# A change to a kernel

A Trainium2 kernel in Tile for eight cores. Each change is traced through the code before it is run; then its result is given, and at the end why.

## The inputs

From the reference program:

~~~python
kernel_name = 'mk_seq_postln_d1_jaxref_r4_f1e456'
_drawn_inputs = setup_float32
def setup_float32(seed: int=0):
    np.random.seed(seed)
    _w = jnp.asarray
    def _L0_attn_setup():
        import jax, jax.numpy as jnp
        import numpy as np
        HIDDEN = 256
        HEADS = 16
        key = jax.random.key(0)
        ks = jax.random.split(key, 7)
        s = 1.0 / np.sqrt(HIDDEN)
        return {'x': jax.random.normal(ks[0], (4, 1024, HIDDEN), dtype=jnp.float32), 'Wq': jax.random.uniform(ks[1], (HIDDEN, HIDDEN), jnp.float32, -s, s), 'bq': jax.random.uniform(ks[2], (HIDDEN,), jnp.float32, -s, s), 'Wk': jax.random.uniform(ks[3], (HIDDEN, HIDDEN), jnp.float32, -s, s), 'bk': jax.random.uniform(ks[4], (HIDDEN,), jnp.float32, -s, s), 'Wv': jax.random.uniform(ks[5], (HIDDEN, HIDDEN), jnp.float32, -s, s), 'bv': jax.random.uniform(ks[6], (HIDDEN,), jnp.float32, -s, s)}
    _L0_attn_in = _L0_attn_setup()
    def _L0_ffn_setup():
        import jax, jax.numpy as jnp
        import numpy as np
        BLOCK = 16
        _GRID = jnp.array([0.0, 0.5, 1.0, 1.5, 2.0, 3.0, 4.0, 6.0], dtype=jnp.float32)
        _MID = jnp.array([0.25, 0.75, 1.25, 1.75, 2.5, 3.5, 5.0], dtype=jnp.float32)
        def fp4_quant_dequant(x):
            shape = x.shape
            xb = x.reshape(shape[:-1] + (shape[-1] // BLOCK, BLOCK))
            scale = jnp.max(jnp.abs(xb), axis=-1, keepdims=True) / 6.0
            scale = jnp.maximum(scale, jnp.float32(1e-12))
            xn = xb / scale
            idx = jnp.searchsorted(_MID, jnp.abs(xn))
            q = _GRID[idx] * jnp.sign(xn) * scale
            return q.reshape(shape)
        def fp4_linear(x, w):
            xq = fp4_quant_dequant(x)
            wq = fp4_quant_dequant(w)
            return jnp.einsum('bsk,nk->bsn', xq, wq)
        key = jax.random.key(0)
        k1, k2, k3, k4 = jax.random.split(key, 4)
        H, I = (256, 704)
        x = jax.random.normal(k1, (4, 1024, H), dtype=jnp.float32)
        w_gate = jax.random.normal(k2, (I, H), dtype=jnp.float32) * 0.02
        w_up = jax.random.normal(k3, (I, H), dtype=jnp.float32) * 0.02
        w_down = jax.random.normal(k4, (H, I), dtype=jnp.float32) * 0.02
        return {'x': x, 'w_gate': w_gate, 'w_up': w_up, 'w_down': w_down}
    _L0_ffn_in = _L0_ffn_setup()
    _d = {'L0_attn_x': _L0_attn_in['x'], 'L0_attn_Wq': _L0_attn_in['Wq'], 'L0_attn_bq': _L0_attn_in['bq'], 'L0_attn_Wk': _L0_attn_in['Wk'], 'L0_attn_bk': _L0_attn_in['bk'], 'L0_attn_Wv': _L0_attn_in['Wv'], 'L0_attn_bv': _L0_attn_in['bv'], 'L0_ffn_w_gate': _L0_ffn_in['w_gate'], 'L0_ffn_w_up': _L0_ffn_in['w_up'], 'L0_ffn_w_down': _L0_ffn_in['w_down']}
    _x0 = _d['L0_attn_x']
    _d['L0_attn_x'] = jax.random.normal(jax.random.fold_in(jax.random.key(0), 1), (8, 512, 256), dtype=_x0.dtype)
    del _x0
    return _d
def setup_float32(seed=0):
    import zlib
    import numpy as np
    out = dict(_drawn_inputs(seed))
    spreads = {}
    factors = {}
    for name, (base, spread) in spreads.items():
        noise = np.random.default_rng([zlib.crc32(name.encode()), seed]).standard_normal(out[name].shape)
        drawn = base * np.exp(spread * noise) if base else spread * noise
        out[name] = jnp.asarray(drawn.astype(out[name].dtype))
    for name, factor in factors.items():
        out[name] = (out[name] * factor).astype(out[name].dtype)
    return out
def setup_inputs():
    return {k: jnp.asarray(v).astype(jnp.bfloat16) for k, v in setup_float32(0).items()}
~~~

## The kernel

This version passes the check below.

~~~python
import math
import concourse.bass as bass
from concourse import mybir
from concourse.masks import make_identity
BF = mybir.dt.bfloat16
F32 = mybir.dt.float32
I16 = mybir.dt.int16
ALU = mybir.AluOpType
ACT = mybir.ActivationFunctionType
AX = mybir.AxisListType
PSUM = bass.MemoryType.PSUM
E = mybir.EngineType
PE, DVE, ACTE, POOL = E.PE, E.DVE, E.Activation, E.Pool
CORES = [list(range(8))]
def input_shard_spec():
    return {
        "L0_attn_x": (("core_a", "core_b", "hbm"), None, None),
        "L0_ffn_w_gate": (("core_a", "core_b", "hbm"), None),
        "L0_ffn_w_up": (("core_a", "core_b", "hbm"), None),
        "L0_ffn_w_down": (("core_a", "core_b", "hbm"), None),
    }
def kernel(tc, ins, outs):
    nc = tc.nc
    out = outs[0]
    x = ins["L0_attn_x"]
    wq, wk, wv = ins["L0_attn_Wq"], ins["L0_attn_Wk"], ins["L0_attn_Wv"]
    bq, bv = ins["L0_attn_bq"], ins["L0_attn_bv"]
    wg, wu, wd = ins["L0_ffn_w_gate"], ins["L0_ffn_w_up"], ins["L0_ffn_w_down"]
    V, S, G, T, SY = nc.vector, nc.scalar, nc.gpsimd, nc.tensor, nc.sync
    with nc.allow_low_precision("bf16 activations"), \
            tc.manual_schedule(engines={PE, DVE, ACTE, POOL}), \
            tc.tile_pool(name="sb", bufs=1) as sb, \
            tc.tile_pool(name="wk", bufs=2) as wkp, \
            tc.tile_pool(name="ps", bufs=4, space=PSUM) as psp:
        def psB(shape, dt, name):
            return psp.tile(shape, dt, name=name, tag="B")
        def psA(shape, dt, name):
            return psp.tile(shape, dt, name=name, tag="A", bufs=2)
        xs = sb.tile([128, 4, 256], BF, name="xs")
        wqs = sb.tile([128, 2, 256], BF, name="wqs")
        wks = sb.tile([128, 2, 256], BF, name="wks")
        wvs = sb.tile([128, 2, 256], BF, name="wvs")
        W = sb.tile([128, 608], BF, name="W")
        bqv = sb.tile([128, 2, 2], BF, name="bqv")
        warm = sb.tile([128, 512], BF, name="warm")
        V.memset(warm[:], 0.0)
        V.memset(W[:, 256:608], 0.0)
        SY.dma_start(out=xs[:], in_=x[0].rearrange("(t p) d -> p t d", p=128))
        SY.dma_start(out=wqs[:], in_=wq.rearrange("(c p) d -> p c d", p=128))
        SY.dma_start(out=wks[:], in_=wk.rearrange("(c p) d -> p c d", p=128))
        SY.dma_start(out=W[0:88, 0:256], in_=wg[:, :])
        SY.dma_start(out=W[88:128, 0:256], in_=wu[0:40, :])
        SY.dma_start(out=W[0:48, 256:512], in_=wu[40:88, :])
        for s in range(2):
            SY.dma_start(out=W[64 + 32 * s:96 + 32 * s, 256:608], in_=wd[:, 352 * s:352 * s + 352])
        SY.dma_start(out=bqv[:, 0, :], in_=bq.rearrange("(c p) -> p c", p=128))
        SY.dma_start(out=wvs[:], in_=wv.rearrange("(c p) d -> p c d", p=128))
        SY.dma_start(out=bqv[:, 1, :], in_=bv.rearrange("(c p) -> p c", p=128))
        S.preload_act_table_set("natural_log_exp_and_others")
        ident = sb.tile([128, 128], BF, name="ident")
        make_identity(nc, ident[:])
        eps = sb.tile([128, 1], F32, name="eps")
        V.memset(eps[:], 1e-5)
        ones = sb.tile([1, 128], BF, name="ones")
        V.memset(ones[:], 1.0)
        bmask = sb.tile([128, 4, 32], BF, name="bmask")
        V.memset(bmask[:], 0.0)
        for j in range(4):
            V.memset(bmask[32 * j:32 * j + 32, j, :], 1.0)
        cen = sb.tile([128, 2, 256], BF, name="cen")
        G.memset(cen[:], -1.0 / 256.0)
        for c in range(2):
            G.tensor_scalar(cen[:, c, 128 * c:128 * c + 128], ident[:], 1.0, -1.0 / 256.0, ALU.mult, ALU.add)
        mine = sb.tile([128, 544], BF, name="mine")
        G.memset(mine[:, 352:544], 0.0)
        pwm = psA([128, 512], F32, "pwm")
        for _ in range(6):
            T.matmul(pwm[:], warm[:, 0:128], warm[:], start=True, stop=True)
        xT = sb.tile([128, 2, 512], BF, name="xT")
        pxT = [psB([128, 512], BF, f"pxT{c}") for c in range(2)]
        for c in range(2):
            for t in range(4):
                T.transpose(pxT[c][:, 128 * t:128 * t + 128], xs[:, t, 128 * c:128 * c + 128], ident[:])
        S.copy(xT[:, 0, :], pxT[0][:])
        V.tensor_copy(xT[:, 1, :], pxT[1][:])
        As = sb.tile([128, 2, 256], BF, name="As")
        pA = psB([128, 2, 256], F32, "pA")
        for c in range(2):
            for e in range(2):
                T.matmul(pA[:, c, :], wqs[:, e, 128 * c:128 * c + 128], wks[:, e, :], start=(e == 0), stop=(e == 1))
        S.copy(As[:, 0, :], pA[:, 0, :])
        V.tensor_copy(As[:, 1, :], pA[:, 1, :])
        pT = psA([128, 2, 512], F32, "pT")
        for c in range(2):
            for k in range(2):
                T.matmul(pT[:, c, :], As[:, k, 128 * c:128 * c + 128], xT[:, k, :], start=(k == 0), stop=(k == 1))
        us = sb.tile([128, 2], F32, name="us")
        pu = psB([128, 2], F32, "pu")
        for c in range(2):
            for e in range(2):
                T.matmul(pu[:, c:c + 1], wks[:, e, 128 * c:128 * c + 128], bqv[:, 0, e:e + 1], start=(e == 0), stop=(e == 1))
        V.tensor_copy(us[:], pu[:])
        Ts = sb.tile([128, 2, 512], BF, name="Ts")
        S.activation(Ts[:, 0, :], pT[:, 0, :], ACT.Identity, bias=us[:, 0:1])
        V.tensor_scalar(Ts[:, 1, :], pT[:, 1, :], us[:, 1:2], None, ALU.add)
        pS = psB([128, 4, 32], F32, "pS")
        for t in range(4):
            for j in range(4):
                r = 128 * t + 32 * j
                for c in range(2):
                    T.matmul(pS[32 * j:32 * j + 32, t, :], Ts[:, c, r:r + 32], xT[:, c, r:r + 32],
                             start=(c == 0), stop=(c == 1), tile_position=(0, 32 * j))
        wvT = sb.tile([128, 2, 256], BF, name="wvT")
        pW = psA([128, 2, 256], F32, "pW")
        for c in range(2):
            for e in range(2):
                T.matmul(pW[:, c, :], wvs[:, e, 128 * c:128 * c + 128], cen[:, e, :], start=(e == 0), stop=(e == 1))
        pb = psB([1, 256], F32, "pb")
        for e in range(2):
            T.matmul(pb[:], bqv[:, 1, e:e + 1], cen[:, e, :], start=(e == 0), stop=(e == 1))
        S.copy(wvT[:], pW[:])
        bvc = sb.tile([1, 256], BF, name="bvc")
        S.copy(bvc[:], pb[:])
        def b3(ap, shape):
            return ap.unsqueeze(2).broadcast_to(shape)
        smax = sb.tile([128, 4], F32, name="smax")
        V.tensor_reduce(smax[:], pS[:], AX.X, ALU.max)
        amW = sb.tile([128, 38], F32, name="amW")
        sd = sb.tile([128, 4, 32], F32, name="sd")
        V.tensor_tensor(sd[:], pS[:], b3(smax[:], [128, 4, 32]), ALU.subtract)
        V.tensor_reduce(amW[:], W[:].rearrange("p (k e) -> p k e", e=16), AX.X, ALU.max, apply_absolute_value=True)
        pe = sb.tile([128, 4, 32], F32, name="pe")
        S.activation(pe[:], sd[:], ACT.Exp)
        ssum = sb.tile([128, 4], F32, name="ssum")
        V.tensor_reduce(ssum[:], pe[:], AX.X, ALU.add)
        sW = sb.tile([128, 38, 2], BF, name="sW")
        V.tensor_scalar(sW[:], b3(amW[:], [128, 38, 2]), 1.0 / 3.0, 2e-12, ALU.mult, ALU.max)
        V.reciprocal(ssum[:], ssum[:])
        rW = sb.tile([128, 38], F32, name="rW")
        V.reciprocal(rW[:], sW[:, :, 0])
        pn = sb.tile([128, 4, 32], BF, name="pn")
        V.tensor_tensor(pn[:], pe[:], b3(ssum[:], [128, 4, 32]), ALU.mult)
        vW = sb.tile([128, 8, 76], BF, name="vW")
        pnT = sb.tile([128, 4, 32], BF, name="pnT")
        V.transpose(pnT[:], pn[:])
        V.tensor_tensor(vW[:].rearrange("p e (k h) -> p e k h", h=2), W[:].rearrange("p (k h e) -> p e k h", h=2, e=8),
                        rW[:].unsqueeze(1).unsqueeze(3).broadcast_to([128, 8, 38, 2]), ALU.mult)
        pt = sb.tile([128, 4, 4, 32], BF, name="pt")
        V.tensor_tensor(pt[:], pnT[:].unsqueeze(2).broadcast_to([128, 4, 4, 32]),
                        bmask[:].unsqueeze(1).broadcast_to([128, 4, 4, 32]), ALU.mult)
        mW = sb.tile([128, 8, 76], I16, name="mW")
        def magic(m, v):
            V.tensor_scalar(m, v.bitcast(I16), 0x7FFF, None, ALU.bitwise_and)
            V.tensor_scalar(m, m.bitcast(BF), 0.75, 64.0, ALU.max, ALU.mult)
        magic(mW[:], vW[:])
        V.tensor_tensor(vW[:], vW[:], mW[:], ALU.add)
        V.tensor_tensor(vW[:], vW[:], mW[:], ALU.subtract)
        qA = sb.tile([128, 8, 32], BF, name="qA")
        qB = sb.tile([128, 8, 44], BF, name="qB")
        sWf = sW[:].rearrange("p k h -> p (k h)")
        V.tensor_tensor(qA[:], vW[:, :, 0:32], sWf[:, 0:32].unsqueeze(1).broadcast_to([128, 8, 32]), ALU.mult)
        qU = sb.tile([48, 8, 32], BF, name="qU")
        V.tensor_tensor(qU[:], vW[0:48, :, 32:64], sWf[0:48, 32:64].unsqueeze(1).broadcast_to([48, 8, 32]), ALU.mult)
        V.tensor_tensor(qB[64:128], vW[64:128, :, 32:76], sWf[64:128, 32:76].unsqueeze(1).broadcast_to([64, 8, 44]), ALU.mult)
        Vs = sb.tile([128, 4, 256], BF, name="Vs")
        for h in range(2):
            pV = psA([128, 2, 256], F32, "pV")
            for i in range(2):
                t = 2 * h + i
                for c in range(2):
                    T.matmul(pV[:, i, :], xT[:, c, 128 * t:128 * t + 128], wvT[:, c, :], start=(c == 0), stop=False)
                T.matmul(pV[:, i, :], ones[:], bvc[:], start=False, stop=True)
            S.copy(Vs[:, 2 * h:2 * h + 2, :], pV[:])
        pY = [psB([128, 2, 256], F32, f"pY{h}") for h in range(2)]
        for h in range(2):
            for i in range(2):
                t = 2 * h + i
                for c in range(2):
                    T.matmul(pY[h][:, i, :], xT[:, c, 128 * t:128 * t + 128], cen[:, c, :], start=(c == 0), stop=False)
                T.matmul(pY[h][:, i, :], pt[:, t].rearrange("p j r -> p (j r)"), Vs[:, t, :], start=False, stop=True)
        pG = psA([128, 2, 176], BF, "pG")
        for c in range(2):
            T.transpose(pG[:, c, 0:128], qA[:, 4 * c:4 * c + 4, :].rearrange("p e k -> p (e k)"), ident[:])
            T.transpose(pG[:, c, 128:176], qU[:, 4 * c:4 * c + 4, :].rearrange("p e k -> p (e k)"), ident[:48, :48])
        V.tensor_copy(mine[:, 0:352].rearrange("p (x e b) -> p x e b", x=4, e=8),
                      pG[:].rearrange("p c (w b e) -> p (c w) e b", w=2, e=8))
        pD = psA([128, 3, 64], BF, "pD")
        qBf = qB[64:128].rearrange("p e b -> p (e b)")
        for ch in range(3):
            n = 128 if ch < 2 else 96
            T.transpose(pD[:n, ch, :], qBf[:, 128 * ch:128 * ch + n], ident[64:128, 64:128])
        V.tensor_copy(mine[:, 352:480], pD[:, 0:2, :].rearrange("p a f -> p (a f)"))
        V.tensor_copy(mine[:96, 480:544], pD[:96, 2, :])
        every = sb.tile([128, 8, 544], BF, name="every")
        with tc.collective(replica_groups=CORES, shared_outs=[every[:]], sems=1) as cc:
            (recv,) = cc.sems
            inc = cc.remote_dma_broadcast_einops(every[:], mine[:], remote_sem=recv, repeat="R p f -> S p R f")
            cc.wait_inc(recv, inc, acquire=[every[:]])
        x1 = sb.tile([128, 4, 8, 32], BF, name="x1")
        xq = sb.tile([128, 4, 8, 32], BF, name="xq")
        xqT = sb.tile([128, 2, 512], BF, name="xqT")
        for h in range(2):
            ssq = wkp.tile([128, 2], F32, name="ssq")
            for i in range(2):
                junk = wkp.tile([128, 256], BF, name="junk")
                S.activation(junk[:], pY[h][:, i, :], ACT.Square, accum_out=ssq[:, i:i + 1])
            am = wkp.tile([128, 2, 16], F32, name="amx")
            V.tensor_reduce(am[:], pY[h][:].rearrange("p t (kb e) -> p t kb e", e=16), AX.X, ALU.max, apply_absolute_value=True)
            rstd = wkp.tile([128, 2], F32, name="rstd")
            S.activation(rstd[:], ssq[:], ACT.Ln, scale=1.0 / 256.0, bias=eps[:])
            S.activation(rstd[:], rstd[:], ACT.Exp, scale=-0.5)
            for i in range(2):
                t = 2 * h + i
                S.activation(x1[:, t].rearrange("p e (k h) -> p e k h", h=2),
                             pY[h][:, i, :].rearrange("p (k h e) -> p e k h", e=8, h=2),
                             ACT.Identity, scale=rstd[:, i:i + 1])
            V.tensor_tensor(am[:], am[:], b3(rstd[:], [128, 2, 16]), ALU.mult)
            s = wkp.tile([128, 2, 32], BF, name="sx")
            s2 = s[:].rearrange("p t (k h) -> p (t k) h", h=2)
            V.tensor_scalar(s2, b3(am[:].rearrange("p t k -> p (t k)"), [128, 32, 2]), 1.0 / 3.0, 2e-12, ALU.mult, ALU.max)
            rr = wkp.tile([128, 32], F32, name="rrx")
            V.reciprocal(rr[:], s2[:, :, 0])
            r = wkp.tile([128, 2, 32], BF, name="rx")
            V.tensor_copy(r[:].rearrange("p t (k h) -> p (t k) h", h=2), b3(rr[:], [128, 32, 2]))
            v = wkp.tile([128, 2, 8, 32], BF, name="vx")
            m = wkp.tile([128, 2, 8, 32], I16, name="mx")
            V.tensor_tensor(v[:], x1[:, 2 * h:2 * h + 2], b3(r[:], [128, 2, 8, 32]), ALU.mult)
            magic(m[:], v[:])
            V.tensor_tensor(v[:], v[:], m[:], ALU.add)
            V.tensor_tensor(v[:], v[:], m[:], ALU.subtract)
            V.tensor_tensor(xq[:, 2 * h:2 * h + 2], v[:], b3(s[:], [128, 2, 8, 32]), ALU.mult)
            pq = psB([128, 2, 256], BF, "pq")
            for i in range(2):
                xf = xq[:, 2 * h + i].rearrange("p e k -> p (e k)")
                for c in range(2):
                    T.transpose(pq[:, c, 128 * i:128 * i + 128], xf[:, 128 * c:128 * c + 128], ident[:])
            if h == 0:
                evac0 = pq
            else:
                S.copy(xqT[:, :, 0:256], evac0[:])
                S.preload_act_table_set("silu_and_others")
                S.copy(xqT[:, :, 256:512], pq[:])
        sg, up, hhs = {}, {}, {}
        def gateup(t):
            for w, store in ((0, sg), (1, up)):
                p = psA([128, 2, 512], F32, "pgu")
                for s in range(2):
                    for c in range(2):
                        o = c * 176 + w * 88
                        T.matmul(p[:, s, 0:352], xqT[:, c, 128 * t:128 * t + 128],
                                 every[:, 4 * s:4 * s + 4, o:o + 88].rearrange("p r (e b) -> p e r b", e=8),
                                 start=(c == 0), stop=(c == 1))
                dst = sb.tile([128, 2, 352], BF, name=f"gu{t}{w}")
                if w == 0:
                    S.activation(dst[:], p[:, :, 0:352], ACT.Silu)
                else:
                    S.copy(dst[:], p[:, :, 0:352])
                store[t] = dst
        SH = [128, 2, 8, 44]
        st8 = {}
        def qa(t, mag):
            hh = wkp.tile(SH, BF, name="hh")
            V.tensor_tensor(hh[:].rearrange("p s e b -> p s (e b)"), sg[t][:], up[t][:], ALU.mult)
            am = wkp.tile([128, 2, 22], F32, name="amh")
            V.tensor_reduce(am[:], hh[:].rearrange("p s e (b h) -> p s b h e", h=2), AX.XY, ALU.max, apply_absolute_value=True)
            s = wkp.tile([128, 2, 44], BF, name="sh")
            s2 = s[:].rearrange("p s (b h) -> p (s b) h", h=2)
            V.tensor_scalar(s2, b3(am[:].rearrange("p s b -> p (s b)"), [128, 44, 2]), 1.0 / 3.0, 2e-12, ALU.mult, ALU.max)
            rr = wkp.tile([128, 44], F32, name="rrh")
            V.reciprocal(rr[:], s2[:, :, 0])
            r = wkp.tile([128, 2, 44], BF, name="rh")
            V.tensor_copy(r[:].rearrange("p s (b h) -> p (s b) h", h=2), b3(rr[:], [128, 44, 2]))
            v = wkp.tile(SH, BF, name="vh")
            m = wkp.tile(SH, I16, name="mh")
            V.tensor_tensor(v[:], hh[:], b3(r[:], SH), ALU.mult)
            if mag == "act":
                sq = wkp.tile(SH, BF, name="sqh")
                S.activation(sq[:], v[:], ACT.Square, scale=math.sqrt(64.0 / 3.0))
                G.tensor_scalar(m[:], sq[:], 128.0 / 3.0, 1.0, ALU.add, ALU.mult)
            else:
                magic(m[:], v[:])
            st8[t] = (v, m, s)
        def qb(t, eng):
            v, m, s = st8[t]
            V.tensor_tensor(v[:], v[:], m[:], ALU.add)
            V.tensor_tensor(v[:], v[:], m[:], ALU.subtract)
            hq = wkp.tile(SH, BF, name="hq")
            eng.tensor_tensor(hq[:], v[:], b3(s[:], SH), ALU.mult)
            hhs[t] = hq
        hTs, p2s, mvs = {}, {}, {}
        def ht(t, eng1):
            pH = psB([128, 2, 3, 128], BF, "pH")
            for s in range(2):
                hf = hhs[t][:, s].rearrange("p e b -> p (e b)")
                for ch in range(3):
                    n = 128 if ch < 2 else 96
                    T.transpose(pH[:n, s, ch, :], hf[:, 128 * ch:128 * ch + n], ident[:])
            hT = wkp.tile([128, 2, 3, 128], BF, name="hT")
            if eng1 is S:
                S.copy(hT[:, :, 0:2, :], pH[:, :, 0:2, :])
                S.copy(hT[:96, :, 2, :], pH[:96, :, 2, :])
            else:
                V.tensor_copy(hT[:, 0, 0:2, :], pH[:, 0, 0:2, :])
                S.copy(hT[:, 1, 0:2, :], pH[:, 1, 0:2, :])
                V.tensor_copy(hT[:96, 0, 2, :], pH[:96, 0, 2, :])
                S.copy(hT[:96, 1, 2, :], pH[:96, 1, 2, :])
            hTs[t] = hT
        def down(t):
            p2 = psB([128, 256], F32, "p2")
            T.matmul(p2[:], ident[:], x1[:, t].rearrange("p e k -> p k e"), start=True, stop=False)
            for s in range(2):
                for ch in range(3):
                    n = 128 if ch < 2 else 96
                    o = 352 + ch * 64 + s * 32
                    T.matmul(p2[:], hTs[t][:n, s, ch, :], every[:n, :, o:o + 32], start=False, stop=(s == 1 and ch == 2))
            p2s[t] = p2
        def stats(t):
            st = wkp.tile([128, 6], F32, name="st2")
            V.bn_stats(st[:], p2s[t][:])
            mv = wkp.tile([128, 2], F32, name="mv2", bufs=4)
            V.bn_aggr(mv[:], st[:])
            mvs[t] = mv
        rsts = {}
        def rs(t):
            rstd = wkp.tile([128, 1], F32, name="rstd2", bufs=4)
            S.activation(rstd[:], mvs[t][:, 1:2], ACT.Ln, bias=eps[:])
            S.activation(rstd[:], rstd[:], ACT.Exp, scale=-0.5)
            rsts[t] = rstd
        def send(t):
            ob = wkp.tile([128, 256], BF, name="ob", bufs=4)
            V.tensor_scalar(ob[:], p2s[t][:], mvs[t][:, 0:1], rsts[t][:, 0:1], ALU.subtract, ALU.mult)
            ga = sb.tile([128, 8, 256], BF, name=f"gath{t}")
            with tc.collective(replica_groups=CORES, shared_outs=[ga[:]], sems=1) as cc:
                (recv,) = cc.sems
                inc = cc.remote_dma_broadcast_einops(ga[:], ob[:], remote_sem=recv, repeat="R p f -> S p R f")
                cc.wait_inc(recv, inc, acquire=[ga[:]])
            SY.dma_start(out=out.rearrange("b (t p) d -> t p b d", p=128)[t], in_=ga[:])
        gateup(0)
        gateup(1)
        qa(0, "act")
        gateup(2)
        qa(1, "act")
        qb(0, G)
        gateup(3)
        S.preload_act_table_set("natural_log_exp_and_others")
        ht(0, S)
        down(0)
        qa(2, "act")
        qb(1, G)
        stats(0)
        rs(0)
        ht(1, S)
        down(1)
        qa(3, "dve")
        send(0)
        qb(2, G)
        stats(1)
        rs(1)
        qb(3, V)
        send(1)
        ht(2, S)
        down(2)
        ht(3, V)
        down(3)
        stats(2)
        rs(2)
        send(2)
        stats(3)
        rs(3)
        send(3)
~~~

## The check

Each version is built for the chip and then run in the instruction-level simulator with its race detector on. The run must end, and the outputs must be finite and agree with the reference within bounds. A version can fail by a data race, a semaphore race, a deadlock, NaN or inf, wrong values, a read of memory that it has not written, or a refusal by the build. The simulator fills memory that was never written with NaN and refuses most reads of bytes that still belong to an earlier tile. Tile gives a tile its slot at its first write; tiles of one tag take their slots in the order in which the code first writes them, while other ready work may be reordered; a deadlock over slots is found when the kernel is built. The race detector takes semaphore waits and drains, with what follows from them, as order. Queue order serves between TensorE's matmuls and transposes, except in the row-tile case below; on another engine it does not order a compute instruction's write after an earlier compute instruction's read, whatever the distance. It also counts as data races, when nothing orders them, two engines on one PSUM bank and 32-partition quadrant, reads included; two matmuls from different row tiles of one tiling mode into one bank and quadrant; and two Pool instructions in which different Q7 cores both read or both write the same 16 partitions, the cores being counted from each operand's start partition. A wait on an engine's compute instruction covers its earlier compute instructions. Most reads of SBUF or PSUM bytes last written under another tensor's name are refused, padding included.

## Change 1, to the kernel above

~~~diff
--- before.py
+++ after.py
@@ -48,12 +48,12 @@
         SY.dma_start(out=xs[:], in_=x[0].rearrange("(t p) d -> p t d", p=128))
         SY.dma_start(out=wqs[:], in_=wq.rearrange("(c p) d -> p c d", p=128))
         SY.dma_start(out=wks[:], in_=wk.rearrange("(c p) d -> p c d", p=128))
+        SY.dma_start(out=bqv[:, 0, :], in_=bq.rearrange("(c p) -> p c", p=128))
         SY.dma_start(out=W[0:88, 0:256], in_=wg[:, :])
         SY.dma_start(out=W[88:128, 0:256], in_=wu[0:40, :])
         SY.dma_start(out=W[0:48, 256:512], in_=wu[40:88, :])
         for s in range(2):
             SY.dma_start(out=W[64 + 32 * s:96 + 32 * s, 256:608], in_=wd[:, 352 * s:352 * s + 352])
-        SY.dma_start(out=bqv[:, 0, :], in_=bq.rearrange("(c p) -> p c", p=128))
         SY.dma_start(out=wvs[:], in_=wv.rearrange("(c p) d -> p c d", p=128))
         SY.dma_start(out=bqv[:, 1, :], in_=bv.rearrange("(c p) -> p c", p=128))
         S.preload_act_table_set("natural_log_exp_and_others")
@@ -74,172 +74,222 @@
         mine = sb.tile([128, 544], BF, name="mine")
         G.memset(mine[:, 352:544], 0.0)
         pwm = psA([128, 512], F32, "pwm")
-        for _ in range(6):
-            T.matmul(pwm[:], warm[:, 0:128], warm[:], start=True, stop=True)
-        xT = sb.tile([128, 2, 512], BF, name="xT")
+        def fill(n, w=512):
+            for _ in range(n):
+                T.matmul(pwm[:, 0:w], warm[:, 0:128], warm[:, 0:w], start=True, stop=True)
+        fill(5)
+        def b3(ap, shape):
+            return ap.unsqueeze(2).broadcast_to(shape)
+        def magic_bits(m, v):
+            V.tensor_scalar(m, v.bitcast(I16), 0x7FFF, None, ALU.bitwise_and)
+        def magic_scale(m):
+            V.tensor_scalar(m, m.bitcast(BF), 0.75, 64.0, ALU.max, ALU.mult)
+        xT = [sb.tile([128, 512], BF, name=f"xT{c}") for c in range(2)]
         pxT = [psB([128, 512], BF, f"pxT{c}") for c in range(2)]
         for c in range(2):
             for t in range(4):
                 T.transpose(pxT[c][:, 128 * t:128 * t + 128], xs[:, t, 128 * c:128 * c + 128], ident[:])
-        S.copy(xT[:, 0, :], pxT[0][:])
-        V.tensor_copy(xT[:, 1, :], pxT[1][:])
-        As = sb.tile([128, 2, 256], BF, name="As")
-        pA = psB([128, 2, 256], F32, "pA")
+        S.copy(xT[0][:], pxT[0][:])
+        V.tensor_copy(xT[1][:], pxT[1][:])
+        As = [sb.tile([128, 256], BF, name=f"As{c}") for c in range(2)]
+        pA = [psB([128, 256], F32, f"pA{c}") for c in range(2)]
         for c in range(2):
             for e in range(2):
-                T.matmul(pA[:, c, :], wqs[:, e, 128 * c:128 * c + 128], wks[:, e, :], start=(e == 0), stop=(e == 1))
-        S.copy(As[:, 0, :], pA[:, 0, :])
-        V.tensor_copy(As[:, 1, :], pA[:, 1, :])
-        pT = psA([128, 2, 512], F32, "pT")
-        for c in range(2):
-            for k in range(2):
-                T.matmul(pT[:, c, :], As[:, k, 128 * c:128 * c + 128], xT[:, k, :], start=(k == 0), stop=(k == 1))
+                T.matmul(pA[c][:], wqs[:, e, 128 * c:128 * c + 128], wks[:, e, :], start=(e == 0), stop=(e == 1))
+        S.copy(As[0][:], pA[0][:])
+        V.tensor_copy(As[1][:], pA[1][:])
         us = sb.tile([128, 2], F32, name="us")
         pu = psB([128, 2], F32, "pu")
         for c in range(2):
             for e in range(2):
                 T.matmul(pu[:, c:c + 1], wks[:, e, 128 * c:128 * c + 128], bqv[:, 0, e:e + 1], start=(e == 0), stop=(e == 1))
-        V.tensor_copy(us[:], pu[:])
-        Ts = sb.tile([128, 2, 512], BF, name="Ts")
-        S.activation(Ts[:, 0, :], pT[:, 0, :], ACT.Identity, bias=us[:, 0:1])
-        V.tensor_scalar(Ts[:, 1, :], pT[:, 1, :], us[:, 1:2], None, ALU.add)
+        S.copy(us[:], pu[:])
+        pT = [psB([128, 512], F32, f"pT{c}") for c in range(2)]
+        for c in range(2):
+            for k in range(2):
+                T.matmul(pT[c][:], As[k][:, 128 * c:128 * c + 128], xT[k][:], start=(k == 0), stop=(k == 1))
+        amW = sb.tile([128, 38], F32, name="amW")
+        V.tensor_reduce(amW[:], W[:].rearrange("p (k e) -> p k e", e=16), AX.X, ALU.max, apply_absolute_value=True)
+        Ts = [sb.tile([128, 512], BF, name=f"Ts{c}") for c in range(2)]
+        S.activation(Ts[0][:], pT[0][:], ACT.Identity, bias=us[:, 0:1])
+        V.tensor_scalar(Ts[1][:], pT[1][:], us[:, 1:2], None, ALU.add)
+        pY = [psA([128, 2, 256], F32, f"pY{h}") for h in range(2)]
+        def resid(h):
+            for i in range(2):
+                t = 2 * h + i
+                for c in range(2):
+                    T.matmul(pY[h][:, i, :], xT[c][:, 128 * t:128 * t + 128], cen[:, c, :],
+                             start=(c == 0), stop=False, skip_group_check=True)
+        wvT = sb.tile([128, 2, 256], BF, name="wvT")
+        pW = psB([128, 2, 256], F32, "pW")
+        for c in range(2):
+            for e in range(2):
+                T.matmul(pW[:, c, :], wvs[:, e, 128 * c:128 * c + 128], cen[:, e, :], start=(e == 0), stop=(e == 1))
+        S.copy(wvT[:], pW[:])
         pS = psB([128, 4, 32], F32, "pS")
         for t in range(4):
             for j in range(4):
                 r = 128 * t + 32 * j
                 for c in range(2):
-                    T.matmul(pS[32 * j:32 * j + 32, t, :], Ts[:, c, r:r + 32], xT[:, c, r:r + 32],
+                    T.matmul(pS[32 * j:32 * j + 32, t, :], Ts[c][:, r:r + 32], xT[c][:, r:r + 32],
                              start=(c == 0), stop=(c == 1), tile_position=(0, 32 * j))
-        wvT = sb.tile([128, 2, 256], BF, name="wvT")
-        pW = psA([128, 2, 256], F32, "pW")
-        for c in range(2):
-            for e in range(2):
-                T.matmul(pW[:, c, :], wvs[:, e, 128 * c:128 * c + 128], cen[:, e, :], start=(e == 0), stop=(e == 1))
         pb = psB([1, 256], F32, "pb")
         for e in range(2):
             T.matmul(pb[:], bqv[:, 1, e:e + 1], cen[:, e, :], start=(e == 0), stop=(e == 1))
-        S.copy(wvT[:], pW[:])
         bvc = sb.tile([1, 256], BF, name="bvc")
         S.copy(bvc[:], pb[:])
-        def b3(ap, shape):
-            return ap.unsqueeze(2).broadcast_to(shape)
+        Vs = sb.tile([128, 4, 256], BF, name="Vs")
+        pVs = []
+        for h in range(2):
+            pV = psB([128, 2, 256], F32, "pV")
+            for i in range(2):
+                t = 2 * h + i
+                for c in range(2):
+                    T.matmul(pV[:, i, :], xT[c][:, 128 * t:128 * t + 128], wvT[:, c, :], start=(c == 0), stop=False)
+                T.matmul(pV[:, i, :], ones[:], bvc[:], start=False, stop=True)
+            pVs.append(pV)
+            resid(h)
+        sW = sb.tile([128, 38, 2], BF, name="sW")
+        V.tensor_scalar(sW[:], b3(amW[:], [128, 38, 2]), 1.0 / 3.0, 2e-12, ALU.mult, ALU.max)
+        rW = sb.tile([128, 38], F32, name="rW")
+        V.reciprocal(rW[:], sW[:, :, 0])
         smax = sb.tile([128, 4], F32, name="smax")
         V.tensor_reduce(smax[:], pS[:], AX.X, ALU.max)
-        amW = sb.tile([128, 38], F32, name="amW")
         sd = sb.tile([128, 4, 32], F32, name="sd")
         V.tensor_tensor(sd[:], pS[:], b3(smax[:], [128, 4, 32]), ALU.subtract)
-        V.tensor_reduce(amW[:], W[:].rearrange("p (k e) -> p k e", e=16), AX.X, ALU.max, apply_absolute_value=True)
         pe = sb.tile([128, 4, 32], F32, name="pe")
         S.activation(pe[:], sd[:], ACT.Exp)
+        vW = sb.tile([128, 8, 76], BF, name="vW")
+        V.tensor_tensor(vW[:].rearrange("p e (k h) -> p e k h", h=2), W[:].rearrange("p (k h e) -> p e k h", h=2, e=8),
+                        rW[:].unsqueeze(1).unsqueeze(3).broadcast_to([128, 8, 38, 2]), ALU.mult)
+        S.copy(Vs[:, 0:2, :], pVs[0][:])
+        S.copy(Vs[:, 2:4, :], pVs[1][:])
         ssum = sb.tile([128, 4], F32, name="ssum")
         V.tensor_reduce(ssum[:], pe[:], AX.X, ALU.add)
-        sW = sb.tile([128, 38, 2], BF, name="sW")
-        V.tensor_scalar(sW[:], b3(amW[:], [128, 38, 2]), 1.0 / 3.0, 2e-12, ALU.mult, ALU.max)
+        mW = sb.tile([128, 8, 76], I16, name="mW")
+        magic_bits(mW[:], vW[:])
         V.reciprocal(ssum[:], ssum[:])
-        rW = sb.tile([128, 38], F32, name="rW")
-        V.reciprocal(rW[:], sW[:, :, 0])
+        magic_scale(mW[:])
         pn = sb.tile([128, 4, 32], BF, name="pn")
         V.tensor_tensor(pn[:], pe[:], b3(ssum[:], [128, 4, 32]), ALU.mult)
-        vW = sb.tile([128, 8, 76], BF, name="vW")
+        V.tensor_tensor(vW[:], vW[:], mW[:], ALU.add)
         pnT = sb.tile([128, 4, 32], BF, name="pnT")
         V.transpose(pnT[:], pn[:])
-        V.tensor_tensor(vW[:].rearrange("p e (k h) -> p e k h", h=2), W[:].rearrange("p (k h e) -> p e k h", h=2, e=8),
-                        rW[:].unsqueeze(1).unsqueeze(3).broadcast_to([128, 8, 38, 2]), ALU.mult)
+        V.tensor_tensor(vW[:], vW[:], mW[:], ALU.subtract)
         pt = sb.tile([128, 4, 4, 32], BF, name="pt")
         V.tensor_tensor(pt[:], pnT[:].unsqueeze(2).broadcast_to([128, 4, 4, 32]),
                         bmask[:].unsqueeze(1).broadcast_to([128, 4, 4, 32]), ALU.mult)
-        mW = sb.tile([128, 8, 76], I16, name="mW")
-        def magic(m, v):
-            V.tensor_scalar(m, v.bitcast(I16), 0x7FFF, None, ALU.bitwise_and)
-            V.tensor_scalar(m, m.bitcast(BF), 0.75, 64.0, ALU.max, ALU.mult)
-        magic(mW[:], vW[:])
-        V.tensor_tensor(vW[:], vW[:], mW[:], ALU.add)
-        V.tensor_tensor(vW[:], vW[:], mW[:], ALU.subtract)
         qA = sb.tile([128, 8, 32], BF, name="qA")
+        qU = sb.tile([48, 8, 32], BF, name="qU")
         qB = sb.tile([128, 8, 44], BF, name="qB")
         sWf = sW[:].rearrange("p k h -> p (k h)")
         V.tensor_tensor(qA[:], vW[:, :, 0:32], sWf[:, 0:32].unsqueeze(1).broadcast_to([128, 8, 32]), ALU.mult)
-        qU = sb.tile([48, 8, 32], BF, name="qU")
         V.tensor_tensor(qU[:], vW[0:48, :, 32:64], sWf[0:48, 32:64].unsqueeze(1).broadcast_to([48, 8, 32]), ALU.mult)
         V.tensor_tensor(qB[64:128], vW[64:128, :, 32:76], sWf[64:128, 32:76].unsqueeze(1).broadcast_to([64, 8, 44]), ALU.mult)
-        Vs = sb.tile([128, 4, 256], BF, name="Vs")
         for h in range(2):
-            pV = psA([128, 2, 256], F32, "pV")
             for i in range(2):
                 t = 2 * h + i
-                for c in range(2):
-                    T.matmul(pV[:, i, :], xT[:, c, 128 * t:128 * t + 128], wvT[:, c, :], start=(c == 0), stop=False)
-                T.matmul(pV[:, i, :], ones[:], bvc[:], start=False, stop=True)
-            S.copy(Vs[:, 2 * h:2 * h + 2, :], pV[:])
-        pY = [psB([128, 2, 256], F32, f"pY{h}") for h in range(2)]
-        for h in range(2):
-            for i in range(2):
-                t = 2 * h + i
-                for c in range(2):
-                    T.matmul(pY[h][:, i, :], xT[:, c, 128 * t:128 * t + 128], cen[:, c, :], start=(c == 0), stop=False)
-                T.matmul(pY[h][:, i, :], pt[:, t].rearrange("p j r -> p (j r)"), Vs[:, t, :], start=False, stop=True)
-        pG = psA([128, 2, 176], BF, "pG")
+                T.matmul(pY[h][:, i, :], pt[:, t].rearrange("p j r -> p (j r)"), Vs[:, t, :], start=False, stop=True,
+                         skip_group_check=True)
+        pG = psB([128, 2, 176], BF, "pG")
         for c in range(2):
             T.transpose(pG[:, c, 0:128], qA[:, 4 * c:4 * c + 4, :].rearrange("p e k -> p (e k)"), ident[:])
             T.transpose(pG[:, c, 128:176], qU[:, 4 * c:4 * c + 4, :].rearrange("p e k -> p (e k)"), ident[:48, :48])
-        V.tensor_copy(mine[:, 0:352].rearrange("p (x e b) -> p x e b", x=4, e=8),
-                      pG[:].rearrange("p c (w b e) -> p (c w) e b", w=2, e=8))
-        pD = psA([128, 3, 64], BF, "pD")
+        pD = psB([128, 3, 64], BF, "pD")
         qBf = qB[64:128].rearrange("p e b -> p (e b)")
         for ch in range(3):
             n = 128 if ch < 2 else 96
             T.transpose(pD[:n, ch, :], qBf[:, 128 * ch:128 * ch + n], ident[64:128, 64:128])
-        V.tensor_copy(mine[:, 352:480], pD[:, 0:2, :].rearrange("p a f -> p (a f)"))
-        V.tensor_copy(mine[:96, 480:544], pD[:96, 2, :])
+        def mine_evac():
+            V.tensor_copy(mine[:, 0:352].rearrange("p (x e b) -> p x e b", x=4, e=8),
+                          pG[:].rearrange("p c (w b e) -> p (c w) e b", w=2, e=8))
+            V.tensor_copy(mine[:, 352:480], pD[:, 0:2, :].rearrange("p a f -> p (a f)"))
+            V.tensor_copy(mine[:96, 480:544], pD[:96, 2, :])
         every = sb.tile([128, 8, 544], BF, name="every")
-        with tc.collective(replica_groups=CORES, shared_outs=[every[:]], sems=1) as cc:
-            (recv,) = cc.sems
-            inc = cc.remote_dma_broadcast_einops(every[:], mine[:], remote_sem=recv, repeat="R p f -> S p R f")
-            cc.wait_inc(recv, inc, acquire=[every[:]])
+        def gather():
+            with tc.collective(replica_groups=CORES, shared_outs=[every[:]], sems=1) as cc:
+                (recv,) = cc.sems
+                inc = cc.remote_dma_broadcast_einops(every[:], mine[:], remote_sem=recv, repeat="R p f -> S p R f")
+                cc.wait_inc(recv, inc, acquire=[every[:]])
         x1 = sb.tile([128, 4, 8, 32], BF, name="x1")
         xq = sb.tile([128, 4, 8, 32], BF, name="xq")
-        xqT = sb.tile([128, 2, 512], BF, name="xqT")
-        for h in range(2):
-            ssq = wkp.tile([128, 2], F32, name="ssq")
+        xqT = [sb.tile([128, 2, 256], BF, name=f"xqT{h}") for h in range(2)]
+        ssq, rstd, am, sx, rr, rx, vx, mx, pq = ([None, None] for _ in range(9))
+        def ln_sq(h):
+            ssq[h] = sb.tile([128, 2], F32, name=f"ssq{h}")
             for i in range(2):
                 junk = wkp.tile([128, 256], BF, name="junk")
-                S.activation(junk[:], pY[h][:, i, :], ACT.Square, accum_out=ssq[:, i:i + 1])
-            am = wkp.tile([128, 2, 16], F32, name="amx")
-            V.tensor_reduce(am[:], pY[h][:].rearrange("p t (kb e) -> p t kb e", e=16), AX.X, ALU.max, apply_absolute_value=True)
-            rstd = wkp.tile([128, 2], F32, name="rstd")
-            S.activation(rstd[:], ssq[:], ACT.Ln, scale=1.0 / 256.0, bias=eps[:])
-            S.activation(rstd[:], rstd[:], ACT.Exp, scale=-0.5)
+                S.activation(junk[:], pY[h][:, i, :], ACT.Square, accum_out=ssq[h][:, i:i + 1])
+        def ln_rs(h):
+            rstd[h] = sb.tile([128, 2], F32, name=f"rstd{h}")
+            S.activation(rstd[h][:], ssq[h][:], ACT.Ln, scale=1.0 / 256.0, bias=eps[:])
+            S.activation(rstd[h][:], rstd[h][:], ACT.Exp, scale=-0.5)
+        def ln_amax(h):
+            am[h] = sb.tile([128, 2, 16], F32, name=f"amx{h}")
+            V.tensor_reduce(am[h][:], pY[h][:].rearrange("p t (kb e) -> p t kb e", e=16), AX.X, ALU.max,
+                            apply_absolute_value=True)
+        def ln_x1(h):
             for i in range(2):
                 t = 2 * h + i
                 S.activation(x1[:, t].rearrange("p e (k h) -> p e k h", h=2),
                              pY[h][:, i, :].rearrange("p (k h e) -> p e k h", e=8, h=2),
-                             ACT.Identity, scale=rstd[:, i:i + 1])
-            V.tensor_tensor(am[:], am[:], b3(rstd[:], [128, 2, 16]), ALU.mult)
-            s = wkp.tile([128, 2, 32], BF, name="sx")
-            s2 = s[:].rearrange("p t (k h) -> p (t k) h", h=2)
-            V.tensor_scalar(s2, b3(am[:].rearrange("p t k -> p (t k)"), [128, 32, 2]), 1.0 / 3.0, 2e-12, ALU.mult, ALU.max)
-            rr = wkp.tile([128, 32], F32, name="rrx")
-            V.reciprocal(rr[:], s2[:, :, 0])
-            r = wkp.tile([128, 2, 32], BF, name="rx")
-            V.tensor_copy(r[:].rearrange("p t (k h) -> p (t k) h", h=2), b3(rr[:], [128, 32, 2]))
-            v = wkp.tile([128, 2, 8, 32], BF, name="vx")
-            m = wkp.tile([128, 2, 8, 32], I16, name="mx")
-            V.tensor_tensor(v[:], x1[:, 2 * h:2 * h + 2], b3(r[:], [128, 2, 8, 32]), ALU.mult)
-            magic(m[:], v[:])
-            V.tensor_tensor(v[:], v[:], m[:], ALU.add)
-            V.tensor_tensor(v[:], v[:], m[:], ALU.subtract)
-            V.tensor_tensor(xq[:, 2 * h:2 * h + 2], v[:], b3(s[:], [128, 2, 8, 32]), ALU.mult)
-            pq = psB([128, 2, 256], BF, "pq")
+                             ACT.Identity, scale=rstd[h][:, i:i + 1])
+        def xsteps(h):
+            sx[h] = sb.tile([128, 2, 32], BF, name=f"sx{h}")
+            rr[h] = sb.tile([128, 32], F32, name=f"rrx{h}")
+            rx[h] = sb.tile([128, 2, 32], BF, name=f"rx{h}")
+            vx[h] = sb.tile([128, 2, 8, 32], BF, name=f"vx{h}")
+            mx[h] = sb.tile([128, 2, 8, 32], I16, name=f"mx{h}")
+            s2 = sx[h][:].rearrange("p t (k h) -> p (t k) h", h=2)
+            v, m = vx[h][:], mx[h][:]
+            return [
+                lambda: V.tensor_tensor(am[h][:], am[h][:], b3(rstd[h][:], [128, 2, 16]), ALU.mult),
+                lambda: V.tensor_scalar(s2, b3(am[h][:].rearrange("p t k -> p (t k)"), [128, 32, 2]), 1.0 / 3.0, 2e-12,
+                                        ALU.mult, ALU.max),
+                lambda: V.reciprocal(rr[h][:], s2[:, :, 0]),
+                lambda: V.tensor_copy(rx[h][:].rearrange("p t (k h) -> p (t k) h", h=2), b3(rr[h][:], [128, 32, 2])),
+                lambda: V.tensor_tensor(v, x1[:, 2 * h:2 * h + 2], b3(rx[h][:], [128, 2, 8, 32]), ALU.mult),
+                lambda: magic_bits(m, v),
+                lambda: magic_scale(m),
+                lambda: V.tensor_tensor(v, v, m, ALU.add),
+                lambda: V.tensor_tensor(v, v, m, ALU.subtract),
+                lambda: V.tensor_tensor(xq[:, 2 * h:2 * h + 2], v, b3(sx[h][:], [128, 2, 8, 32]), ALU.mult),
+            ]
+        def xtrans(h):
+            pq[h] = psB([128, 2, 256], BF, "pq")
             for i in range(2):
                 xf = xq[:, 2 * h + i].rearrange("p e k -> p (e k)")
                 for c in range(2):
-                    T.transpose(pq[:, c, 128 * i:128 * i + 128], xf[:, 128 * c:128 * c + 128], ident[:])
-            if h == 0:
-                evac0 = pq
-            else:
-                S.copy(xqT[:, :, 0:256], evac0[:])
-                S.preload_act_table_set("silu_and_others")
-                S.copy(xqT[:, :, 256:512], pq[:])
+                    T.transpose(pq[h][:, c, 128 * i:128 * i + 128], xf[:, 128 * c:128 * c + 128], ident[:])
+        ln_sq(0)
+        ln_amax(0)
+        mine_evac()
+        gather()
+        ln_rs(0)
+        ln_sq(1)
+        ln_x1(0)
+        ln_rs(1)
+        x0, x1s = xsteps(0), xsteps(1)
+        for k in range(4):
+            x0[k]()
+        ln_amax(1)
+        ln_x1(1)
+        x0[4]()
+        x1s[0]()
+        x0[5]()
+        x1s[1]()
+        x0[6]()
+        x1s[2]()
+        x0[7]()
+        x1s[3]()
+        x0[8]()
+        x0[9]()
+        fill(6)
+        xtrans(0)
+        S.preload_act_table_set("silu_and_others")
+        S.copy(xqT[0][:], pq[0][:])
+        for k in range(4, 10):
+            x1s[k]()
         sg, up, hhs = {}, {}, {}
         def gateup(t):
             for w, store in ((0, sg), (1, up)):
@@ -247,7 +297,7 @@
                 for s in range(2):
                     for c in range(2):
                         o = c * 176 + w * 88
-                        T.matmul(p[:, s, 0:352], xqT[:, c, 128 * t:128 * t + 128],
+                        T.matmul(p[:, s, 0:352], xqT[t // 2][:, c, 128 * (t % 2):128 * (t % 2) + 128],
                                  every[:, 4 * s:4 * s + 4, o:o + 88].rearrange("p r (e b) -> p e r b", e=8),
                                  start=(c == 0), stop=(c == 1))
                 dst = sb.tile([128, 2, 352], BF, name=f"gu{t}{w}")
@@ -260,33 +310,45 @@
         st8 = {}
         def qa(t, mag):
             hh = wkp.tile(SH, BF, name="hh")
-            V.tensor_tensor(hh[:].rearrange("p s e b -> p s (e b)"), sg[t][:], up[t][:], ALU.mult)
             am = wkp.tile([128, 2, 22], F32, name="amh")
-            V.tensor_reduce(am[:], hh[:].rearrange("p s e (b h) -> p s b h e", h=2), AX.XY, ALU.max, apply_absolute_value=True)
             s = wkp.tile([128, 2, 44], BF, name="sh")
             s2 = s[:].rearrange("p s (b h) -> p (s b) h", h=2)
-            V.tensor_scalar(s2, b3(am[:].rearrange("p s b -> p (s b)"), [128, 44, 2]), 1.0 / 3.0, 2e-12, ALU.mult, ALU.max)
             rr = wkp.tile([128, 44], F32, name="rrh")
-            V.reciprocal(rr[:], s2[:, :, 0])
             r = wkp.tile([128, 2, 44], BF, name="rh")
-            V.tensor_copy(r[:].rearrange("p s (b h) -> p (s b) h", h=2), b3(rr[:], [128, 44, 2]))
             v = wkp.tile(SH, BF, name="vh")
             m = wkp.tile(SH, I16, name="mh")
-            V.tensor_tensor(v[:], hh[:], b3(r[:], SH), ALU.mult)
+            st8[t] = (v, m, s)
+            ops = [
+                lambda: V.tensor_tensor(hh[:].rearrange("p s e b -> p s (e b)"), sg[t][:], up[t][:], ALU.mult),
+                lambda: V.tensor_reduce(am[:], hh[:].rearrange("p s e (b h) -> p s b h e", h=2), AX.XY, ALU.max,
+                                        apply_absolute_value=True),
+                lambda: V.tensor_scalar(s2, b3(am[:].rearrange("p s b -> p (s b)"), [128, 44, 2]), 1.0 / 3.0, 2e-12,
+                                        ALU.mult, ALU.max),
+                lambda: V.reciprocal(rr[:], s2[:, :, 0]),
+                lambda: V.tensor_copy(r[:].rearrange("p s (b h) -> p (s b) h", h=2), b3(rr[:], [128, 44, 2])),
+                lambda: V.tensor_tensor(v[:], hh[:], b3(r[:], SH), ALU.mult),
+            ]
             if mag == "act":
-                sq = wkp.tile(SH, BF, name="sqh")
-                S.activation(sq[:], v[:], ACT.Square, scale=math.sqrt(64.0 / 3.0))
-                G.tensor_scalar(m[:], sq[:], 128.0 / 3.0, 1.0, ALU.add, ALU.mult)
+                def sq():
+                    q = wkp.tile(SH, BF, name="sqh")
+                    S.activation(q[:], v[:], ACT.Square, scale=math.sqrt(64.0 / 3.0))
+                    G.tensor_scalar(m[:], q[:], 128.0 / 3.0, 1.0, ALU.add, ALU.mult)
+                ops.append(sq)
             else:
-                magic(m[:], v[:])
-            st8[t] = (v, m, s)
+                ops += [lambda: magic_bits(m[:], v[:]), lambda: magic_scale(m[:])]
+            return ops
         def qb(t, eng):
             v, m, s = st8[t]
-            V.tensor_tensor(v[:], v[:], m[:], ALU.add)
-            V.tensor_tensor(v[:], v[:], m[:], ALU.subtract)
             hq = wkp.tile(SH, BF, name="hq")
-            eng.tensor_tensor(hq[:], v[:], b3(s[:], SH), ALU.mult)
             hhs[t] = hq
+            return [
+                lambda: V.tensor_tensor(v[:], v[:], m[:], ALU.add),
+                lambda: V.tensor_tensor(v[:], v[:], m[:], ALU.subtract),
+                lambda: eng.tensor_tensor(hq[:], v[:], b3(s[:], SH), ALU.mult),
+            ]
+        def run(ops):
+            for o in ops:
+                o()
         hTs, p2s, mvs = {}, {}, {}
         def ht(t, eng1):
             pH = psB([128, 2, 3, 128], BF, "pH")
@@ -336,30 +398,40 @@
                 cc.wait_inc(recv, inc, acquire=[ga[:]])
             SY.dma_start(out=out.rearrange("b (t p) d -> t p b d", p=128)[t], in_=ga[:])
         gateup(0)
+        xtrans(1)
+        V.tensor_copy(xqT[1][:], pq[1][:])
         gateup(1)
-        qa(0, "act")
         gateup(2)
-        qa(1, "act")
-        qb(0, G)
+        a0 = qa(0, "act")
+        run(a0)
+        a1 = qa(1, "act")
+        run(a1)
         gateup(3)
         S.preload_act_table_set("natural_log_exp_and_others")
+        def mix(a, b):
+            a[0]()
+            b[0]()
+            a[1]()
+            b[1]()
+            a[2]()
+            b[2]()
+            run(a[3:])
+        mix(qa(2, "act"), qb(0, G))
         ht(0, S)
         down(0)
-        qa(2, "act")
-        qb(1, G)
+        mix(qa(3, "dve"), qb(1, G))
+        ht(1, S)
+        down(1)
+        run(qb(2, G))
         stats(0)
         rs(0)
-        ht(1, S)
-        down(1)
-        qa(3, "dve")
+        ht(2, S)
+        down(2)
+        run(qb(3, V))
         send(0)
-        qb(2, G)
         stats(1)
         rs(1)
-        qb(3, V)
         send(1)
-        ht(2, S)
-        down(2)
         ht(3, V)
         down(3)
         stats(2)
~~~

### Trace

1. The diff in order.
 - The `bq` load moves ahead of the gate/up/down loads.
 - `fill` wraps the warm-up matmuls into `pwm` (tag A). It is called with 5 early and with 6 later.
 - `xT`, `As`, `Ts`, `pA`, `pT` and `xqT` split into per-half tiles. `pT`, `pW`, `pV`, `pG` and `pD` move to tag B.
 - `pY` moves from tag B to tag A. Its residual matmuls go into `resid(h)`, and its attention matmuls come later with `skip_group_check=True`.
 - The softmax and weight-quantisation DVE ops interleave, and the layer norm is split into helpers.
 - `mine_evac` and `gather` follow `ln_amax(0)`.
 - `qa`/`qb` return op lists, interleaved by `mix`, and the tail order changes.

2. The `bq` move: both `bqv` loads still write disjoint columns, and `pu` and `pb` read after them by tile dependency. Nothing changes except issue time.

3. PSUM space. The largest tag B tile is `[128, 2, 256]` F32, 2048 bytes, so four slots take 4 banks. The largest tag A tile is `pgu`, `[128, 2, 512]` F32, 4096 bytes, so two slots take 4 banks. The total is 8 banks, exactly the 16 KiB per partition, and it fits.

4. Tag B by hand. First writes go pxT0, pxT1, pA0, pA1, pu, pT0, pT1, pW, pS, pb, pV, pV, pG, pD, pq0, pq1, then a `pH` and a `p2` by turns for each `t`.
 - `pu` can take the slot of pxT0, freed by `S.copy(xT[0][:], pxT[0][:])`, which precedes it.
 - `pT` can take the slots of pxT1 and pA0, freed by copies issued earlier on DVE and ACT.
 - At the two `pV` tiles the possible holders are pS, pb, pV0 and pV1, which is four. The earlier tiles `pT` and `pW` are freed by the `Ts` ops and by `S.copy(wvT[:], pW[:])`.
 - `pG` and `pD` wait on `S.copy(bvc...)`, the `sd` subtract or the `Vs` copies. None of these needs a later PE instruction. Tag B makes progress.

5. Tag A by hand. `pwm` is first written by `fill(5)` and takes slot 0. In the `pV` loop, trip h=0 ends in `resid(0)`, so `pY0` takes slot 1. Trip h=1 ends in `resid(1)`, whose first matmul is the first write of `pY1`. Does a slot exist for this third tile?

6. Slot 0 frees after the last access of `pwm`. That access is no longer `fill(5)`: after the steps of `x0` comes `fill(6)`, which runs `T.matmul(pwm[:, 0:w], ...)` again on the same tile object. The release of `pwm` depends on all its accessors, so it follows these six matmuls. They stand on PE after `resid(1)`, after the attention matmuls and after the `pG`/`pD` transposes.

7. Slot 1 frees after the last reader of `pY0`. The readers are `ln_sq(0)`, `ln_amax(0)` and `ln_x1(0)`, which need the matmul `T.matmul(pY[h][:, i, :], pt[:, t]..., start=False, stop=True...)`. That matmul is on PE and also after `resid(1)`. Both releases therefore sit behind the instruction waiting for a slot.

8. Could PE take `fill(6)` ahead of `resid(1)`? Its operands `warm` and `pwm` have been ready since the start, so a free reordering scheduler could do so and release slot 0. The kernel, however, opens `tc.manual_schedule(engines={PE, DVE, ACTE, POOL})`, which names PE. Read as holding PE to the written order, it leaves `resid(1)` at the head of the PE stream with no slot. The implementation of `manual_schedule` is not printed, so this reading carries some residual doubt. A mid-kernel `fill(6)` placed just before `xtrans(0)` makes sense only with that order kept.

9. In the old code `pwm` ended before `pT`, the second tag A tile, and `pY` used tag B with four slots. The old order never had three overlapping lives on two slots.

10. If the build got past this, what do the `pY` groups hold? `pY[h]` is 2 × 256 F32 = 2048 bytes, one bank. `resid(h)` runs i=0 c=0 with start, i=0 c=1, then i=1 c=0 with start. The Trainium skill's PSUM page says that a starting matmul clears the written bits of the whole 2 KiB bank over the quadrants it writes. So the i=1 start clears the bits of `pY[h][:, 0, :]`. The later attention matmul on i=0 has `start=False`, finds clear bits and overwrites the residual instead of adding. The old code finished i=0 with its `pt` matmul before starting i=1. Token tiles t=0 and t=2 would lose their residual: finite, wrong values. `skip_group_check=True` alters no written bit in the printed code.

11. `mix` and the slots of `sh` (bufs=2): `a[2]` of `qa(2)` first-writes the third `sh` tile, and slot 0 of that tag is read by `b[2]` of `qb(0, G)`, traced one line later. Does this lock? `b[2]` runs on Pool and needs only `b[1]`, which DVE issues before `a[2]`. Pool has no earlier instruction waiting on `a[2]`, so Pool proceeds and DVE then resumes. `vh` is rewritten only at `a[5]`, after `b[2]`. `mix(qa(3, "dve"), qb(1, G))` has the same shape and closes the same way.

12. The remaining reads have writers. `mine_evac` writes columns 0 to 479 on all partitions and 480 to 543 on 96, with the rest from `G.memset(mine[:, 352:544], 0.0)`. `xqT[t // 2]` is indexed with offsets 0 and 128 inside 256 columns, and `xqT[1]` is copied before `gateup(2)`. Each `x1s[k]` follows `ln_amax(1)` and `ln_x1(1)`.

13. Ranking. Two faults stand. Three overlapping tag A lives on two slots form a cycle that the build meets before anything runs: `resid(1)` waits for a release that lies behind it on PE. The cleared written bits would spoil the values only if the build let `fill(6)` go early. The forecast is a deadlock found at build, with wrong values as the alternative.

Verdict before the run: it deadlocks (chance of passing: 3 in 100).

### Result

The version deadlocked.

~~~text
concourse.bass_interp.DeadlockException: Deadlock detected!
Tile pY1_197 (needed by I-262, InstMatmult from kernel.py::121) is waiting for a slot of tag 'A' of pool 'ps' (bufs=2); all of that tag's slots are held by pY0_196, pwm_147.
If the tiles on a line above must be live at the same time, raise bufs= for their tag or give some of them another tag.
Core 0, ins I-263, InstMatmult from kernel.py::121 deadlocked waiting for instruction I-262, InstMatmult from kernel.py::121 to start in instruction I-263
Core 0, ins I-264, InstMatmult from kernel.py::121 deadlocked waiting for instruction I-263, InstMatmult from kernel.py::121 to start in instruction I-264
Core 0, ins I-300, InstMatmult from kernel.py::192 deadlocked waiting for instruction I-265, InstMatmult from kernel.py::121 to start in instruction I-300
Core 0, ins I-301, InstMatmult from kernel.py::192 deadlocked waiting for instruction I-300, InstMatmult from kernel.py::192 to start in instruction I-301
Core 0, ins I-302, InstMatmult from kernel.py::192 deadlocked waiting for instruction I-263, InstMatmult from kernel.py::121 to start in instruction I-302
Core 0, ins I-302, InstMatmult from kernel.py::192 deadlocked waiting for instruction I-301, InstMatmult from kernel.py::192 to start in instruction I-302
Core 0, ins I-303, InstMatmult from kernel.py::192 deadlocked waiting for instruction I-265, InstMatmult from kernels/tile_own_e
~~~

## Trying a fix

Steps 5 to 8 found it: pY1_197 (I-262) waits for tag A, bufs=2, held by pY0_196 and by pwm_147, which `fill(6)` keeps. The message is cut at I-303. The late fill needs its own tile; step 10's cleared bits need one bank per `i`.

~~~diff
--- before.py
+++ after.py
@@ -75,8 +75,8 @@
         G.memset(mine[:, 352:544], 0.0)
         pwm = psA([128, 512], F32, "pwm")
-        def fill(n, w=512):
+        def fill(p, n, w=512):
             for _ in range(n):
-                T.matmul(pwm[:, 0:w], warm[:, 0:128], warm[:, 0:w], start=True, stop=True)
-        fill(5)
+                T.matmul(p[:, 0:w], warm[:, 0:128], warm[:, 0:w], start=True, stop=True)
+        fill(pwm, 5)
         def b3(ap, shape):
             return ap.unsqueeze(2).broadcast_to(shape)
@@ -114,5 +114,6 @@
         S.activation(Ts[0][:], pT[0][:], ACT.Identity, bias=us[:, 0:1])
         V.tensor_scalar(Ts[1][:], pT[1][:], us[:, 1:2], None, ALU.add)
-        pY = [psA([128, 2, 256], F32, f"pY{h}") for h in range(2)]
+        pYt = [psA([128, 2, 512], F32, f"pY{h}") for h in range(2)]
+        pY = [p[:, :, 0:256] for p in pYt]
         def resid(h):
             for i in range(2):
@@ -285,5 +286,6 @@
         x0[8]()
         x0[9]()
-        fill(6)
+        pwm2 = psB([128, 512], F32, "pwm2")
+        fill(pwm2, 6)
         xtrans(0)
         S.preload_act_table_set("silu_and_others")
~~~

`pwm` now ends with the five early matmuls, so `pY1` gets its slot. `pwm2` can take the tag B slot of a copied `pV`. Each `pY` half has its own bank, so the start for `i=1` spares the residual of `i=0`. The wider tile is 4096 bytes, as `pgu` is, and the total stays 8 banks. The risk left is a race or slot cycle in the reordered tail, which the deadlock hid. Chance of passing: 84 in 100.

The patched version passed the check.

The pass confirms that the patched version builds, runs and agrees with the reference in the simulator; it was not run on a chip. The patch cures the slot cycle for the check and keeps the late `fill`, which now takes a turn in tag `B`. No run tested the bank split alone, so that hunk is not proven. `skip_group_check=True` stays on the `pY` matmuls.

## Why change 1 failed

The deciding rule is Tile's: a tile takes its slot at its first write, and the slot frees only after the last access of its holder. With the tensor engine kept in written order, the release of at least one slot of the tag must not depend on the waiter or on anything behind it. In the patched version the release of `pY0` still lies behind `resid(1)`, but that of `pwm` does not. Before the change, the last matmul into `pwm` preceded `pT`, the next tile of tag `A`, and `pY` used tag `B` with four slots.

On a chip. The build stops while the instructions are being ordered, so no program exists and nothing reaches a chip.

The trace in hindsight. The forecast of a deadlock found at build was right, and steps 5 to 7 decided it.

Step 8 rested on `manual_schedule`, whose code is not printed. The message bears its reading out: the build did not move `fill(6)` ahead of `resid(1)`.

Step 10's second fault was never run alone: the deadlock came first, and the patched version mends both at once.

To carry over. When a change reuses an early tile later, or moves accumulators to another pool tag, list that tag's tiles by first write and last access, and check for each first write that at least one slot is free or has a release that does not lie, directly or through other engines, behind the waiting instruction on an engine kept in written order.
